# A change to a kernel

A Trainium2 kernel in raw Bass. Each change is traced through the code before it is run; then its result is given, and at the end why.

## The inputs

From the reference program:

~~~python
kernel_name = 'mk_conv_seq_d4_conv_nchw64_r4_4caf64'
~~~

The reference program's inputs, by name, type and shape:

~~~text
x: float32 [8, 16, 64, 64]
L0_conv_gn_w: float32 [16]
L0_conv_gn_b: float32 [16]
L0_conv_gate_w: float32 [16, 16]
L0_conv_gate_b: float32 [16]
L0_conv_upd_w: float32 [16, 16]
L0_conv_upd_b: float32 [16]
L1_conv_w1: float32 [96, 16]
L1_conv_g1: float32 [96]
L1_conv_b1: float32 [96]
L1_conv_m1: float32 [96]
L1_conv_v1: float32 [96]
L1_conv_wd: float32 [96, 1, 3, 3]
L1_conv_g2: float32 [96]
L1_conv_b2: float32 [96]
L1_conv_m2: float32 [96]
L1_conv_v2: float32 [96]
L1_conv_we: float32 [8, 16, 96]
L1_conv_g3: float32 [16]
L1_conv_b3: float32 [16]
L1_conv_m3: float32 [16]
L1_conv_v3: float32 [16]
L1_conv_wr: float32 [8, 16]
L1_conv_br: float32 [8]
L2_conv_w1: float32 [16, 16, 3, 3]
L2_conv_b1: float32 [16]
L2_conv_ow1: float32 [18, 16, 3, 3]
L2_conv_ob1: float32 [18]
L2_conv_g1: float32 [16]
L2_conv_be1: float32 [16]
L2_conv_w2: float32 [16, 16, 3, 3]
L2_conv_b2: float32 [16]
L2_conv_ow2: float32 [18, 16, 3, 3]
L2_conv_ob2: float32 [18]
L2_conv_g2: float32 [16]
L2_conv_be2: float32 [16]
L3_conv_centers1: float32 [16, 144]
L3_conv_gamma1: float32 [16]
L3_conv_beta1: float32 [16]
L3_conv_centers2: float32 [16, 144]
L3_conv_gamma2: float32 [16]
L3_conv_beta2: float32 [16]
~~~

## The kernel

This version passes the check below. Parts that the changes do not touch are left out, as marked.

~~~python
from contextlib import ExitStack
import numpy as np
import concourse.bass as bass
from concourse import mybir
F32 = mybir.dt.float32
I32 = mybir.dt.int32
BF16 = mybir.dt.bfloat16
ALU = mybir.AluOpType
ACT = mybir.ActivationFunctionType
AX = mybir.AxisListType
P = 128
B, C, H, W = 8, 16, 64, 64
N = H * W
CH = 512
NCH = N // CH
PIECE = N // 4
CR = CH // W
HID, NT = 96, B * 96 // P
Q = 32
NG3 = HID // Q
NGRP = B * NG3
E = 8
K = 9
PW = W + 2
# ... lines 25 to 33 left out
WB = [11, 11, 10]
NU = len(WB)
# ... lines 36 to 41 left out
TW = 22
# ... lines 43 to 49 left out
CHUNKS = [(8 * c + 1 if c else 0, min(8 * c + 9, H)) for c in range(NCHUNK)]
# ... lines 51 to 54 left out
REACH = 67
SPAN = REACH + 1
NG = 5
VEC = {}
for name, width in [("gn_w", 1), ("gn_b", 1), ("gate_b", 1), ("upd_b", 1), ("g3", 1), ("b3", 1), ("m3", 1),
# ... lines 60 to 79 stand in the diff
                    ("blkhot", BLK), ("steps", 2 * SPAN + 1), ("rows", BR), ("columns", W), ("ident_q", Q), ("ramp", W),
                    ("minus_q", 1), ("image4", 4), ("limit", 1), ("minus_limit", 1), ("mid", 1)]:
    CONST[name] = (sum(w for _, w in CONST.values()), width)
NCONST = sum(w for _, w in CONST.values())
def constants():
    c = np.zeros((P, NCONST), np.float32)
    p = np.arange(P)
    def put(name, value):
        o, w = CONST[name]
        c[:, o:o + w] = value
    put("ident", p[:, None] == p[None, :])
    put("same_image", p[:, None] // C == p[None, :] // C)
    put("same_channel", p[:, None] % C == p[None, :] % C)
    put("same_pair", p[:, None] // 2 == p[None, :] // 2)
    put("blkhot", p[:, None] % BLK == np.arange(BLK)[None, :])
# ... lines 95 to 112 left out
def build(nc, x, const, entries, vectors, weights, offset_weights, hidden_weights, out):
    with ExitStack() as ctx:
# ... lines 115 to 117 left out
        def place(width, at=None):
            if at is None:
                at = taken[0]
                taken[0] += width
            assert at + width <= SIZE, (at, width)
            return at
        def ap(at, dims, p0=0, pn=P):
            return bass.AP(arena, at + p0 * SIZE, [[SIZE, pn]] + [list(d) for d in dims])
        def cols(at, n, p0=0, pn=P):
            return ap(at, [[1, n]], p0, pn)
        CON = place(NCONST)
        VE = place(NVEC)
        WR = place(NWREP)
        def con(name, i=0, n=None):
            o, w = CONST[name]
            return cols(CON + o + i, w if n is None else n)
# ... lines 134 to 151 stand in the diff
        assert 2 * K * Q <= (2 + NT) * P and K * 64 <= NGRP * Q and 2 * K * Q + K * 64 <= NT * K * Q
        BIG = taken[0]
        T_HID = [place(N) for _ in range(NT)]
        T_PAD = [place(PADN) for _ in range(4)]
        XIN = place(N)
        INS = ER * W
        GS = ER * TW
        RING = 3
# ... lines 160 to 162 left out
        assert (NB - 1) % 3 == 0
        G = IN_AT[2] + INK
        YA = G + RING * 3 * GS
        XA = YA + N
# ... lines 167 to 187 left out
        psum = ctx.enter_context(nc.psum_tensor("psum", [P, 8, CH], F32))
        def ps(bank, off, n, pn=P):
            return psum[0:pn, bank, off:off + n]
# ... lines 191 to 194 left out
        def ap_ps(bank, dims, off=0):
            return bass.AP(psum, bank * CH + off, [[8 * CH, P]] + [list(d) for d in dims])
        def sem(name):
            return ctx.enter_context(nc.semaphore(name))
# ... lines 199 to 204 left out
        s_w0, s_hw, s_wo = sem("gate_weights_ready"), sem("hidden_weights_loaded"), sem("out_weights_ready")
        s_xr0, s_xr1 = [sem("pair_0_spread_0"), sem("pair_0_spread_1")], [sem("pair_1_spread_0"), sem("pair_1_spread_1")]
        s_xr2, s_xr3 = sem("pair_2_spread"), sem("pair_3_spread")
        s_dvd = sem("depthwise_halves_by_vector")
        s_woz = sem("out_weights_cleared")
        s_lz, s_gb, s_lb = sem("scan_resets_written"), sem("layer0_biases_ready"), sem("layer0_bias_products_ready")
        s_gate, s_upd = sem("gate_products_ready"), sem("update_products_ready")
# ... lines 212 to 218 stand in the diff
        s_c1 = sem("hidden_products_ready")
        s_relu = sem("hidden_chunks_written")
        s_clip = sem("hidden_halves_clipped")
        s_dw, s_dwa = sem("depthwise_products_ready"), sem("depthwise_relu_written")
        s_diag = sem("diagonals_ready")
# ... lines 224 to 228 left out
        s_ob = sem("offset_bias_ready")
# ... lines 230 to 256 left out
        HALF = N // 2
        HALF_ROWS = H // 2 + 2
        def dw_bank(step):
            return 0 if (len(TENSOR_HALVES) - 1 - step) % 2 == 0 else 4
        def blocks_before(step):
            return 2 + sum(len(blocks) for blocks in BLOCKS[:step])
# ... lines 263 to 273 stand in the diff
        NBV = 2 * NT + 1 + NG3
        BV = small(NBV)
        BT2 = small(NT)
        S3, B3 = small(1), small(1)
        WDS = small(NT * K)
        XS = small(1)
        FM = small(4 * 4 * 8)
        FMAX = small(8)
        OB = small(2)
        OBQ = small(4)
        COUNT = small(1)
        ENTRY = small(6)
        LAST = small(1)
        C2 = small(2)
        T0, T1, T2, T3, T4, T5 = T_HID
# ... lines 289 to 350 left out
        def _(sp):
# ... lines 352 to 355 left out
            sp.dma_start(cols(CON, NCONST), const).then_inc(s_const, 16)
            sp.dma_start(cols(VE, NVEC), vectors).then_inc(s_vec, 16)
            sp.dma_start(cols(WR, NWREP), weights).then_inc(s_wrep, 16)
            sp.dma_start(cols(W_HID, NT * P), hidden_weights).then_inc(s_hw, 16)
            sp.wait_ge(s_padz, 1)
            for first in (0, W + HALO):
                for r in range(2):
                    sp.dma_start(bass.AP(xt_d.tensor, (r * XQ + first) * 4 * H * C, [[H * C, 4 * HALO], [1, H * C]]),
                                 cols(T_PAD[3], H * C, 0, 4 * HALO)).then_inc(s_zp, 16)
            for pair in (0, 2):
                for ch in range(NCH):
                    sp.wait_ge(s_xsum, ch + 1)
                    sp.dma_start(cols(spread_pair(pair, ch // 4), CH, Q * (ch % 4), Q),
                                 cols(XIN + ch * CH, CH, Q * pair, Q)
                                 ).then_inc(s_xr0[ch // 4] if pair == 0 else s_xr2, 16)
# ... lines 371 to 378 left out
            def arrange_batch(L, n):
                sp.wait_ge(s_ds[min(SLOTS * n + SLOTS, H - 1) // BLK], 64 * (L + 1))
# ... lines 381 to 384 left out
                def taps(ky, at, step, row, rows):
                    for axis in range(2):
                        sp.dma_start(bass.AP(batch_d.tensor, (2 * n * ER + axis * in_rows(n)) * W + at,
                                             [[2 * NB * INS, B], [step, 3], [1, rows * W]]),
                                     bass.AP(off_d.tensor, (axis * B * KP + 3 * (ky + 1)) * N + row * W,
                                             [[KP * N, B], [N, 3], [1, rows * W]])).then_inc(s_ar[n % 4], 16)
# ... lines 391 to 403 left out
            sp.wait_ge(s_c1, NCH * NT)
# ... lines 405 to 436 left out
        def _(dve):
            v = nc.vector
            count = [0]
            def link(ins):
                count[0] += 1
                ins.then_inc(s_v, 1)
                dve.wait_ge(s_v, count[0])
# ... lines 444 to 464 left out
            for ch in range(NCH):
                if ch % 2 == 0:
                    dve.wait_ge(s_x[ch // 2], 16)
                ins = chunk_stats(XIN, ch)
            link(ins)
            channel_stats()
            dve.wait_ge(s_vec, 16)
            v.tensor_scalar(cols(BV, NT), vec("v1", 0, NT), EPS, None, ALU.add)
            v.tensor_scalar(cols(BV + NT, NT), vec("v2", 0, NT), EPS, None, ALU.add)
# ... lines 474 to 479 stand in the diff
                return v.tensor_tensor(ap(at, [[width, B], [1, width]]),
                                       ap(WR + WREP[name][0], [[0, B], [1, width]]),
                                       ap(CON + o, [[C, B], [0, width]]), ALU.mult)
            by_image(W_GATE, "gate", C).then_inc(s_w0, 1)
            by_image(W_UPD, "upd", C).then_inc(s_w0, 1)
            norm_coefficients(0, 2, vec("gn_w"), vec("gn_b"))
            dve.wait_ge(s_coef, 1)
            dve.wait_ge(s_w0, 2)
            v.tensor_scalar(cols(W_GATE_X, P), cols(W_GATE, P), cols(NC_, 1), None, ALU.mult).then_inc(s_w0, 1)
            v.tensor_scalar(cols(W_UPD_X, P), cols(W_UPD, P), cols(NC_, 1), None, ALU.mult).then_inc(s_w0, 1)
            dve.wait_ge(s_lb, 1)
            v.tensor_tensor(cols(UB, 1), ps(7, 1, 1), vec("upd_b"), ALU.add)
            link(v.tensor_tensor(cols(GB, 1), ps(7, 0, 1), vec("gate_b"), ALU.add))
# ... lines 493 to 498 left out
            link(v.tensor_tensor(cols(B2Q + NG3, NG3), cols(SD2, NG3), vec("g2q", 0, NG3), ALU.mult))
# ... lines 500 to 504 left out
            link(v.tensor_tensor(cols(B2Q, NG3), vec("b2q", 0, NG3), cols(B2Q, NG3), ALU.subtract))
# ... lines 506 to 508 left out
            v.tensor_tensor(ap(WDS, [[K, NT], [1, K]]), ap(VE + VEC["wd"][0], [[K, NT], [1, K]]),
                            ap(BN + 2 * NT, [[1, NT], [0, K]]), ALU.mult).then_inc(s_bnc, 1)
            dve.wait_ge(s_gb, 1)
            dve.wait_ge(s_lz, 1)
            for ch in range(NCH):
                at = ch * CH
                dve.wait_ge(s_g_act, ch + 1)
                dve.wait_ge(s_upd, ch + 1)
                v.scalar_tensor_tensor(cols(T0 + at, CH), ps(4 + ch % 4, 0, CH), cols(UB, 1), cols(T3 + at, CH),
                                       ALU.add, ALU.mult).then_inc(s_blend, 1)
                dve.wait_ge(s_blend, ch + 1)
                link(v.tensor_tensor_scan(cols(T4 + at, CH), cols(T1 + at, CH), cols(T0 + at, CH), 0.0, ALU.mult,
                                          ALU.add))
                ins = v.tensor_tensor(ap(T5 + ch * CR, [[1, CR], [H, W]]), ap(T3 + at, [[W, CR], [1, W]]),
                                      ap(T4 + at, [[W, CR], [1, W]]), ALU.mult)
            link(ins)
# ... lines 525 to 545 stand in the diff
                part = cols(T_PAD[t % 4] + first * PW, (end - first) * PW)
                v.tensor_scalar(part, part, 6.0, None, ALU.min).then_inc(s_clip, 1)
            def clip_depthwise(step):
                t, half = TENSOR_HALVES[step]
                dve.wait_ge(s_dwa, 4 * step + 4)
                part = cols(T_HID[t] + half * HALF, HALF)
                v.tensor_scalar(part, part, 6.0, None, ALU.min).then_inc(s_hid, 1)
            def depthwise(t, half, first, end):
                if first == 0:
                    dve.wait_ge(s_clip, 2 * t + 2)
                acc = ap(T_HID[t] + half * HALF, [[W, H // 2], [1, W]])
                for k in range(first, end):
                    tap = ap(T_PAD[t % 4] + (half * H // 2 + k // 3) * PW + k % 3, [[PW, H // 2], [1, W]])
                    weight = cols(WDS + t * K + k, 1)
                    if k == 0:
                        link(v.tensor_scalar(acc, tap, weight, cols(BT2 + t, 1), ALU.mult, ALU.add))
                    else:
                        link(v.scalar_tensor_tensor(acc, tap, weight, acc, ALU.mult, ALU.add))
                if end == K:
# ... lines 565 to 634 stand in the diff
            v.memset(ap(XA + 3 * XW - 2, [[XW, H], [1, 4]]), 0.0)
            link(v.memset(cols(XA + (H + 2) * XW + 2, XN - (H + 2) * XW - 2), 0.0))
            for ch in range(NCH):
                dve.wait_ge(s_projn, ch + 1)
                v.tensor_tensor(xa_rows(ch), ap(PROJ + (ch % 2) * CH, [[W, CR], [1, W]]),
                                ap(XIN + ch * CH, [[W, CR], [1, W]]), ALU.add).then_inc(s_xa, 1)
            def copy_columns(L, g_):
                dve.wait_ge(s_tp, 8 * L + g_ + 1)
                v.tensor_copy(ap(XT + 4 * g_ * C, [[C, 4], [H // 2 * C, B], [1, C]]),
                              ap_ps(g_, [[P, 4], [C, B], [1, C]])).then_inc(s_xtv, 1)
            def bound_offsets(L, m):
# ... lines 646 to 651 left out
                v.tensor_tensor(ap(d1, [[W, 4 * 8], [1, W]], 0, 64), ap(d1, [[W, 4 * 8], [1, W]], 0, 64),
                                ap(CON + CONST["ramp"][0], [[0, 4 * 8], [1, W]], 0, 64), ALU.add).then_inc(s_d1, 1)
            def reach(L, m):
# ... lines 655 to 657 left out
                if m == 3:
                    dve.wait_ge(s_red, 4 * (L + 1))
                    v.tensor_reduce(cols(FMAX, 8), ap(FM, [[1, 8], [8, 16]]), AX.X, ALU.max).then_inc(s_am, 1)
            def batch(L, n):
# ... lines 662 to 665 left out
                for u in range(NU):
                    unit = NU * n + u
                    part = lambda at: ap(at + u * TW, [[W, rows], [1, 2 * WB[u]]])
                    term = lambda d: ap(g_at(unit, d), [[TW, rows], [1, 2 * WB[u]]])
                    dve.wait_ge(s_nd, UNITS * L + unit + 1)
                    v.scalar_tensor_tensor(term(0), term(0), 0.0, part(tx), ALU.min, ALU.mult)
                    v.scalar_tensor_tensor(term(1), term(1), 1.0, part(tx), ALU.subtract, ALU.mult)
                    v.scalar_tensor_tensor(term(2), part(ty), 0.0, part(tx), ALU.min, ALU.mult).then_inc(s_g, 1)
                    if u == 1 and 1 <= n < NB - 1:
                        spread_windows(L, n + 1)
            def spread_windows(L, n):
                c, parts = window_rows(n)
                dve.wait_ge(s_zc[c % 2], 64 * (NCHUNK // 2 * L + c // 2 + 1))
                dve.wait_ge(s_un, UNITS * L + NU * max(n - 1, 0))
                for a, b in parts:
                    for i in range(2):
                        ins = spread_part(v, c, a, b, i)
                ins.then_inc(s_zv, 1)
# ... lines 684 to 700 left out
            def far_block(L):
# ... lines 702 to 727 left out
                v.tensor_tensor(ap(FW, [[C, B], [1, C]]),
                                ap(WR + WREP[f"cw{L}"][0] + kx * C + ky * (3 * C), [[0, B], [1, C]]),
                                ap(CON + CONST["same_image"][0], [[C, B], [0, C]]), ALU.mult).then_inc(s_rw, 1)
# ... lines 731 to 887 left out
        def _(act):
# ... lines 889 to 896 left out
            a.activation(cols(ROUT, 1), con("mid"), ACT.Sigmoid)
            act.wait_ge(s_gb, 1)
            for ch in range(NCH):
                act.wait_ge(s_gate, ch + 1)
                a.activation(cols(T3 + ch * CH, CH), ps(ch % 4, 0, CH), ACT.Sigmoid, bias=cols(GBN, 1), scale=-1.0)
                a.activation(ap(T1 + ch * CH + 1, [[W, CR], [1, W - 1]]), ap_ps(ch % 4, [[W, CR], [1, W - 1]], 1),
                             ACT.Sigmoid, bias=cols(GB, 1)).then_inc(s_g_act, 1)
            act.wait_ge(s_g_act, NCH)
            for ch in range(NCH):
                first = max(ch * CR, 1)
                many = ch * CR + CR - first
                ins = a.activation(ap(T2 + first, [[1, many], [H, W]]), ap(T3 + first * W, [[W, many], [1, W]]),
# ... lines 909 to 914 stand in the diff
                    act.wait_ge(s_zp, 64)
                if t >= 4:
                    act.wait_ge(s_dw, 4 + 4 * max(step for step, part in enumerate(TENSOR_HALVES) if part[0] == t - 4))
                    act.wait_ge(s_dvd, sum(part[0] <= t - 4 for part in VECTOR_HALVES))
                for i in range(4):
                    ch = 4 * half + i
                    act.wait_ge(s_c1, NCH * t + ch + 1)
                    a.activation(pad_rows(T_PAD[t % 4], ch * CR + 1, 1), ap_ps(bank + i, [[W, CR], [1, W]]),
                                 ACT.Relu, bias=cols(BN + NT + t, 1), scale=cols(BN + t, 1)).then_inc(s_relu, 1)
            def depthwise_relu(step):
# ... lines 925 to 940 stand in the diff
            for ch in range(NCH):
                act.wait_ge(s_proj, ch + 1)
                if ch >= 2:
                    act.wait_ge(s_xa, ch - 1)
                a.activation(cols(PROJ + (ch % 2) * CH, CH), ps((ch + 4) % 8, 0, CH), ACT.Identity, bias=cols(B3, 1),
                             scale=cols(S3, 1)).then_inc(s_projn, 1)
            def copy_columns(L, g_):
                act.wait_ge(s_tp, 8 * L + g_ + 1)
                a.activation(ap(XT + 4 * g_ * C, [[C, 4], [H // 2 * C, B], [1, C]]),
                             ap_ps(g_, [[P, 4], [C, B], [1, C]]), ACT.Copy).then_inc(s_xta, 1)
            def copy_offsets(L, m):
# ... lines 952 to 954 left out
                for i in range(4):
                    act.wait_ge(s_cv, 16 * L + 4 * m + i + 1)
                    a.activation(cols(RAW + m % 2 * NATS + i * CH, CH), ps(conv_bank(m) + i, 0, CH), ACT.Identity,
                                 bias=cols(OB + L, 1)).then_inc(s_cve, 1)
            def spread_windows(L, n):
                c, parts = window_rows(n)
                act.wait_ge(s_zc[c % 2], 64 * (NCHUNK // 2 * L + c // 2 + 1))
                act.wait_ge(s_un, UNITS * L + NU * max(n - 1, 0))
                for a, b in parts:
                    for i in (2, 3):
                        ins = nc.scalar.activation(*spread_views(c, a, b, i), ACT.Copy, scale=con("image4", i, 1))
                ins.then_inc(s_za, 1)
            def distances(L, n):
                act.wait_ge(s_in[n % 3], in_count(L, n))
                tx = cols(in_at(n, 0), in_rows(n) * W)
                a.activation(tx, tx, ACT.Abs, bias=con("minus_q")).then_inc(s_u, 1)
            def y_terms(L, unit):
                n, u = divmod(unit, NU)
                if unit >= RING:
                    act.wait_ge(s_un, UNITS * L + unit - RING + 1)
                part = ap(in_at(n, 1) + u * TW, [[W, in_rows(n)], [1, 2 * WB[u]]])
                term = lambda d: ap(g_at(unit, d), [[TW, in_rows(n)], [1, 2 * WB[u]]])
                a.activation(term(0), part, ACT.Copy, scale=-1.0)
                a.activation(term(1), part, ACT.Abs).then_inc(s_nd, 1)
            def copy_samples(L, unit):
                n, u = divmod(unit, NU)
                w, bank = WB[u], unit % 2 * 2
                act.wait_ge(s_un, UNITS * L + unit + 1)
# ... lines 983 to 992 left out
            def copy_rows(L, j):
# ... lines 994 to 996 left out
                for s in range(2):
                    for own, new in row_parts(4 + 2 * (j % 2) + s, s, rho, y, min(GR * j + GR + 1, H) - y):
                        ins = a.activation(own, new, ACT.Copy)
                ins.then_inc(s_yc, 1)
            act.wait_ge(s_ob, 1)
            for L in range(2):
                act.wait_ge(s_xa, NCH * (L + 1))
                copy_offsets(L, 0)
                for g_ in (0, 2, 4, 6):
                    copy_columns(L, g_)
# ... lines 1007 to 1017 stand in the diff
                act.wait_ge(s_xs[1], 64 * (L + 1))
                for unit in range(UNITS):
                    if unit == 2 * NU:
                        for m in range(4):
                            act.wait_ge(s_ds[m], 64 * (L + 1))
                        act.wait_ge(s_red, 4 * (L + 1))
                    copy_samples(L, unit)
                    n, u = divmod(unit, NU)
                    if unit + RING < UNITS:
                        y_terms(L, unit + RING)
                    if u == NU - 1 and n + 2 < NB:
                        distances(L, n + 2)
                        spread_windows(L, n + 2)
# ... lines 1031 to 1035 left out
                for ch in range(NCH):
                    a.activation(cols(YA + ch * CH, CH), cols(YA + ch * CH, CH), ACT.Relu, bias=cols(NC_ + 1, 1),
                                 scale=cols(NC_, 1)).then_inc(s_nrm, 1)
            for L in range(2):
# ... lines 1040 to 1059 left out
                if L == 0:
                    act.wait_ge(s_cz, 1)
                    for i in range(4):
                        a.activation(ap(XP3 + i * PAIRN + PW + 1, [[PW, REGION], [1, W]]),
                                     ap(D3 + 2 * i * CH, [[W, REGION], [1, W]]), ACT.Relu, bias=cols(NC_ + 1, 1),
                                     scale=cols(NC_, 1)).then_inc(s_x3, 1)
                else:
                    for ch in range(NCH):
                        act.wait_ge(s_fin, ch + 1)
                        a.activation(cols(OUT3 + ch * CH, CH), cols(D3 + ch * CH, CH), ACT.Relu,
                                     bias=cols(NC_ + 1, 1)).then_inc(s_res, 1)
        @block.tensor
        def _(pe):
            t_ = nc.tensor
            def group_sums(n, mask):
                pe.wait_ge(s_stat, n + 1)
                t_.matmul(ps(0, 0, 2), con(mask), cols(MV, 2), start=True, stop=True).then_inc(s_grp, 1)
# ... lines 1077 to 1081 left out
            t_.matmul(ps(7, 1, 1), cols(W_UPD, P), cols(NC_ + 1, 1), start=True, stop=True).then_inc(s_lb, 1)
            pe.wait_ge(s_w0, 4)
            for ch in range(NCH):
# ... lines 1085 to 1092 left out
                t_.matmul(ps(4 + ch % 4, 0, CH), cols(W_UPD_X, P), cols(XIN + ch * CH, CH), start=True,
                          stop=True).then_inc(s_upd, 1)
# ... lines 1095 to 1097 left out
            def first_hidden():
                for ch in range(NCH):
                    pe.wait_ge(s_xsum, ch + 1)
                    t_.matmul(ps(dw_bank(ch // 4) + ch % 4, 0, CH), cols(W_HID, P), cols(XIN + ch * CH, CH), start=True,
                              stop=True).then_inc(s_c1, 1)
            def hidden(t, half, bank):
# ... lines 1104 to 1110 left out
                for i in range(4):
                    for j in range(4):
                        pair = (4 * t + j) // (2 * NG3)
                        ins = t_.matmul(ps_q(j, bank + i), cols(W_HID + t * P + Q * j, Q, Q * i, Q),
                                        cols(spread_pair(pair, half), CH, Q * i, Q), start=True, stop=True)
# ... lines 1116 to 1122 stand in the diff
                    pe.wait_ge(s_dwa, 4 * (step - 1))
                if step >= 1:
                    pe.wait_ge(s_relu, 4 * blocks_before(step))
                pe.wait_ge(s_clip, 2 * t + half + 1)
                pending = list(BLOCKS[step])
                for k in range(K):
                    if k == FIRST_TAP:
                        if step >= 1:
# ... lines 1131 to 1139 stand in the diff
                            row = (4 * half + j) * CR + k // 3
                            ins = t_.matmul(ps_q(j, dw_bank(step) + i), cols(W_DIAG + (t * K + k) * Q, Q, Q * i, Q),
                                            ap(T_PAD[t % 4] + row * PW + k % 3, [[PW, CR], [1, W]], Q * i, Q),
                                            start=(k == 0), stop=(k == K - 1))
                            if k == K - 1 and j == 3:
                                ins.then_inc(s_dw, 1)
            def project(half):
                mine = [[n for n in range(2 * NG3 * pair, 2 * NG3 * (pair + 1)) if (n // 4, half) not in VECTOR_HALVES]
                        for pair in range(4)]
                wide = [(part, t, pair) for part, (t, pair, half_) in enumerate(WIDE) if half_ == half]
                for m in range(2 * NG3):
                    for j in range(4):
                        for pair in range(4):
                            n = 2 * NG3 * pair + m
                            if n not in mine[pair]:
                                continue
# ... lines 1156 to 1165 stand in the diff
                            ins = t_.matmul(ps_q(pair, 4 * (1 - half) + j), cols(W_WIDE + part * Q, Q),
                                            cols(T_HID[t] + half * HALF + j * CH, CH), start=False, stop=True)
                        ins.then_inc(s_proj, 1)
            first_hidden()
            pe.wait_ge(s_diag, NT)
            for step in range(len(TENSOR_HALVES)):
                depthwise(step)
            pe.wait_ge(s_wo, 1)
            for half in range(2):
                pe.wait_ge(s_hid, 1 + max(step for step, part in enumerate(TENSOR_HALVES) if part[1] == half))
# ... lines 1176 to 1178 left out
            for L in range(2):
# ... lines 1180 to 1198 left out
                def sample(unit):
                    n, u = divmod(unit, NU)
                    w, bank = WB[u], unit % 2 * 2
                    pe.wait_ge(s_g, UNITS * L + unit + 1)
# ... lines 1203 to 1205 left out
                    if unit >= 2:
                        pe.wait_ge(s_se, UNITS * L + unit - 1)
# ... lines 1208 to 1225 left out
                def contract(j, first=0, end=K):
# ... lines 1227 to 1232 left out
                    for k in range(first, end):
                        for r in range(2):
                            for s in range(2):
                                bank = 4 + 2 * (j % 2) + s
# ... lines 1237 to 1271 left out
                def far_block():
# ... lines 1273 to 1275 left out
                    for ax in range(2):
                        axis = 1 - ax
# ... lines 1278 to 1286 left out
                    t_.matmul(ps(1, 0, BPX), cols(FW, P), cols(FACC, BPX), start=True, stop=True).then_inc(s_rp, 1)
# ... lines 1288 to 1328 left out
            for L in range(2):
# ... lines 1330 to 1338 left out
                group_sums(3 + L, "same_channel")
        @block.gpsimd
        def _(pool):
            g = nc.gpsimd
            g.memset(ap(T1, [[W, H]]), 0.0)
            g.memset(ap(T2, [[H, W]]), 0.0).then_inc(s_lz, 1)
            for buf in T_PAD:
                whole = H * C // PW + 1 if buf == T_PAD[3] else 1
                g.memset(cols(buf, whole * PW + 1), 0.0)
                g.memset(ap(buf + (whole + 1) * PW - 1, [[PW, H - whole], [1, 2]]), 0.0)
                ins = g.memset(cols(buf + (PW - 1) * PW - 1, PW + 1), 0.0)
# ... lines 1350 to 1355 stand in the diff
                pool.wait_ge(s_xta, 4 * L + groups[0])
                pool.wait_ge(s_xtv, 4 * L + groups[1])
                for half in range(2):
                    for r in range(2):
                        g.dma_start(bass.AP(xt_d.tensor, ((r * XQ + HALO) * 4 * H + half * H // 2 + first) * C,
                                             [[4 * H * C, W], [H * C, 4], [1, (end - first) * C]]),
                                     ap(XT + r * 4 * H // 2 * C + first * C, [[H // 2 * C, 4], [1, (end - first) * C]],
                                        64 * half, 64)).then_inc(s_xs[part], 16)
            def load_windows(L, c):
# ... lines 1365 to 1370 left out
                for r in range(2):
                    for blk, many in ((0, NBK - 1), (NBK - 1, 1)):
                        g.dma_start(ap(ZC + c % 2 * ZCS + blk * ZCB, [[ZCB, many], [1, (end - first) * C]], 64 * r, 64),
                                     bass.AP(xt_d.tensor, ((r * XQ + X0[blk]) * 4 * H + first) * C,
                                             [[H * C, 4 * QW], [X0[1] * 4 * H * C, many], [1, (end - first) * C]])
# ... lines 1376 to 1384 left out
                                            [[0, QW // 2], [2 * NB * INS, 4], [1, 2 * in_rows(n) * W]])
                                    ).then_inc(s_in[n % 3], 16)
            for pair in (1, 3):
                for ch in range(NCH):
                    pool.wait_ge(s_xsum, ch + 1)
# ... lines 1390 to 1395 stand in the diff
                store_columns(L, 1)
                load_windows(L, 0)
                load_batch(L, 0)
                load_windows(L, 1)
                load_batch(L, 1)
# ... lines 1401 to 1408 left out
def layout(i):
    f = lambda a: np.ascontiguousarray(np.asarray(a), dtype=np.float32)
# ... lines 1411 to 1413 left out
    def vec(name, value):
        o, w = VEC[name]
        vectors[:, o:o + w] = value.reshape(P, w)
    def wrep(name, value):
        o, w = WREP[name]
        weights[:, o:o + w] = value.reshape(P, w)
    per_channel = lambda a: np.tile(f(a), B)
    for name, key in [("gn_w", "L0_conv_gn_w"), ("gn_b", "L0_conv_gn_b"), ("gate_b", "L0_conv_gate_b"),
# ... lines 1422 to 1425 left out
                      ("beta1", "L3_conv_beta2")]:
        vec(name, per_channel(i[key]))
    by_tile = lambda a: np.tile(f(a), (B,) + (1,) * (f(a).ndim - 1)).reshape(NT, P, -1).transpose(1, 0, 2)
    for name in ("g1", "b1", "m1", "v1", "g2", "b2", "m2", "v2"):
        vec(name, by_tile(i["L1_conv_" + name]))
# ... lines 1431 to 1437 stand in the diff
        ob[1, :, :, :K] = f(i[f"L2_conv_ob{n + 1}"]).reshape(K, 2)[:, 0]
        vec(f"ob{n}", ob)
# ... lines 1440 to 1448 stand in the diff
        w = f(i[f"L2_conv_w{n + 1}"]).reshape(C, C, K)
        samp = offset_weights[n, :, 2 * K * Q:].reshape(2, 4, C, K, 4, C)
        for axis in range(2):
            for b in range(2):
                conv[:, b, :, axis, :, b, :K] = ow[:, 1 - axis].transpose(1, 2, 0)
        for b in range(4):
            samp[:, b, :, :, b, :] = w.transpose(1, 2, 0)
        wrep(f"cw{n}", per_image(w.transpose(1, 2, 0).reshape(C, -1)))
        cen = f(i[f"L3_conv_centers{n + 1}"])
        wrep(f"dt{n}", per_image(cen.reshape(C, C, K).transpose(1, 2, 0).reshape(C, -1)))
        wrep(f"cn{n}", per_image(cen))
    w1 = f(i["L1_conv_w1"])
    hidden_weights = np.zeros((P, NT, 4, Q), np.float32)
    for t in range(NT):
# ... lines 1463 to 1480 left out
~~~

## The check

Each version is built for the chip and then run in the instruction-level simulator with its race detector on. The run must end, and the outputs must be finite and agree with the reference within bounds. A version can fail by a data race, a semaphore race, a deadlock, NaN or inf, wrong values, a read of memory that it has not written, or a refusal by the build. The simulator fills memory that was never written with NaN and refuses most reads of bytes that still belong to an earlier tile.

## Change 1, to the kernel above

~~~diff
--- before.py
+++ after.py
@@ -60,20 +60,20 @@
                     ("v3", 1), ("dg0", 1), ("dbe0", 1), ("db0", 1), ("dg1", 1), ("dbe1", 1), ("db1", 1),
                     ("gamma0", 1), ("beta0", 1), ("gamma1", 1), ("beta1", 1),
                     ("g1", NT), ("b1", NT), ("m1", NT), ("v1", NT), ("g2", NT), ("b2", NT), ("m2", NT),
-                    ("v2", NT), ("wd", NT * K), ("br", E), ("ob0", 1), ("ob1", 1), ("g2q", NG3), ("b2q", NG3),
+                    ("v2", NT), ("wd", NT * K), ("br", 1), ("ob0", 1), ("ob1", 1), ("g2q", NG3), ("b2q", NG3),
                     ("m2q", NG3), ("v2q", NG3)]:
     VEC[name] = (sum(w for _, w in VEC.values()), width)
 NVEC = sum(w for _, w in VEC.values())
 WREP = {}
-for name, width in [("gate", C), ("upd", C), ("wr", E),
+for name, width in [("gate", C), ("upd", C), ("wr", P),
                     ("cw0", K * C), ("cw1", K * C), ("dt0", K * C),
                     ("dt1", K * C), ("cn0", K * C), ("cn1", K * C), ("we", NG3 * E * C)]:
     WREP[name] = (sum(w for _, w in WREP.values()), width)
 NWREP = sum(w for _, w in WREP.values())
-TENSOR_HALVES = ((0, 0), (0, 1), (1, 0), (2, 0), (2, 1), (3, 0), (4, 0), (5, 0), (4, 1))
-VECTOR_HALVES = ((1, 1), (3, 1), (5, 1))
-BLOCKS = (((1, 0), (1, 1)), ((2, 0), (2, 1)), ((3, 0),), ((3, 1),), ((4, 0),), ((4, 1), (5, 0)), ((5, 1),), (), ())
-ROUTE_STEP = 2
+TENSOR_HALVES = ((0, 0), (1, 0), (1, 1), (2, 0), (3, 0), (4, 0), (4, 1), (5, 0), (5, 1))
+VECTOR_HALVES = ((0, 1), (2, 1), (3, 1))
+BLOCKS = (((1, 0), (1, 1)), ((2, 0), (2, 1)), ((3, 0), (3, 1)), ((4, 0), (4, 1)), ((5, 0), (5, 1)), (), (), (), ())
+ROUTE_STEP, MIX_STEP = 7, 8
 FIRST_TAP, SECOND_TAP = 3, 6
 CONST = {}
 for name, width in [("ident", P), ("same_image", P), ("same_channel", P), ("same_pair", P),
@@ -134,18 +134,18 @@
         def vec(name, i=0, n=1, pn=P):
             o, _ = VEC[name]
             return cols(VE + o + i, n, 0, pn)
-        SMALL = place(800)
+        SMALL = place(720)
         small_at = [SMALL]
         def small(n):
             small_at[0] += n
-            assert small_at[0] <= SMALL + 800
+            assert small_at[0] <= SMALL + 720
             return small_at[0] - n
         MATS = place(2 * P + NT * P + NGRP * Q + NT * K * Q)
         W_GATE, W_UPD, W_HID = MATS, MATS + P, MATS + 2 * P
         W_OUT = W_HID + NT * P
         W_WIDE = place(4 * Q)
         W_DIAG = W_OUT + NGRP * Q
-        W_XS, W_WR = W_GATE, W_UPD
+        W_MIX = MATS + 2 * K * Q
         W_GATE_X, W_UPD_X = W_DIAG, W_DIAG + P
         W_CONV = [MATS, W_DIAG]
         W_S64 = [W_OUT, W_DIAG + 2 * K * Q]
@@ -212,7 +212,8 @@
         s_g_act, s_blend = sem("gate_chunks_ready"), sem("update_chunks_ready")
         s_xsum, s_pool_w, s_route, s_rsig = (sem("layer0_ready"), sem("pooled_weights_ready"),
                                              sem("routing_logits_ready"), sem("routing_ready"))
-        s_rl = sem("routing_biased")
+        s_mixw, s_mix, s_wide = (sem("routing_spread_over_channels"), sem("mixed_weights_ready"),
+                                 sem("wide_weights_ready"))
         s_bn, s_bnstd = sem("bn_variance_ready"), sem("bn_deviation_ready")
         s_bnc = sem("bn_coefficients_ready")
         s_padz = sem("hidden_padding_cleared")
@@ -263,11 +264,13 @@
         XR = T_HID[4]
         WIDE = [(t, pair, half) for t, half in VECTOR_HALVES for pair in range(4)
                 if any(n // (2 * NG3) == pair for n in range(4 * t, 4 * t + 4))]
-        assert len(WIDE) == 4
+        assert len(WIDE) <= 4
         def spread_pair(pair, half):
             return XR + (2 * pair + half) * CH
         STAT, MV, GV, NC_ = small(6 * NCH), small(4), small(4), small(4)
-        ROUT, ROUTL = small(B * E), small(B * E)
+        ROUT = small(max(B, C))
+        XSP = small(NCH)
+        W_XS = small(B)
         BN = small(3 * NT)
         B2Q = small(2 * NG3)
         GB, GBN, UB = small(1), small(1), small(1)
@@ -474,6 +477,14 @@
             v.tensor_scalar(cols(BV + 2 * NT + 1, NG3), vec("v2q", 0, NG3), EPS, None, ALU.add)
             v.tensor_scalar(cols(BV + 2 * NT, 1), vec("v3"), EPS, None, ALU.add).then_inc(s_bn, 1)
             dve.wait_ge(s_const, 16)
+            for L in range(2):
+                ins = v.tensor_tensor(cols(OB + L, 1), vec(f"ob{L}"), con("mid"), ALU.add)
+            link(v.memset(cols(OBQ, 4), 0.0))
+            link(ins)
+            for axis in range(2):
+                ins = v.tensor_scalar(cols(OBQ + 2 * axis, 2, 64 * axis, 64), cols(OB, 2, 64 * axis, 64), 0.25, None,
+                                      ALU.mult)
+            ins.then_inc(s_ob, 1)
             dve.wait_ge(s_wrep, 16)
             def by_image(at, name, width):
                 o, _ = CONST["same_image"]
@@ -525,21 +536,9 @@
             dve.wait_ge(s_a, 1)
             link(v.tensor_tensor_scan(cols(T1, N), cols(T2, N), cols(T5, N), 0.0, ALU.mult, ALU.add))
             for ch in range(NCH):
-                v.tensor_tensor(ap(XIN + ch * CH, [[W, CR], [1, W]]), ap(XIN + ch * CH, [[W, CR], [1, W]]),
-                                ap(T1 + ch * CR, [[1, CR], [H, W]]), ALU.add).then_inc(s_xsum, 1)
-            dve.wait_ge(s_bnc, 1)
-            for L in range(2):
-                ins = v.tensor_tensor(cols(OB + L, 1), vec(f"ob{L}"), con("mid"), ALU.add)
-            link(ins)
-            link(v.memset(cols(OBQ, 4), 0.0))
-            for axis in range(2):
-                ins = v.tensor_scalar(cols(OBQ + 2 * axis, 2, 64 * axis, 64), cols(OB, 2, 64 * axis, 64), 0.25, None,
-                                      ALU.mult)
-            ins.then_inc(s_ob, 1)
-            for t in range(NT):
-                v.tensor_tensor(ap(W_DIAG + t * K * Q, [[Q, K], [1, Q]]),
-                                ap(CON + CONST["ident_q"][0], [[0, K], [1, Q]]),
-                                ap(WDS + t * K, [[1, K], [0, Q]]), ALU.mult).then_inc(s_diag, 1)
+                v.tensor_tensor_reduce(ap(XIN + ch * CH, [[W, CR], [1, W]]), ap(XIN + ch * CH, [[W, CR], [1, W]]),
+                                       ap(T1 + ch * CR, [[1, CR], [H, W]]), 1.0, 0.0, ALU.add, ALU.add,
+                                       cols(XSP + ch, 1)).then_inc(s_xsum, 1)
             def clip_hidden(t, half):
                 first, end = (0, HALF_ROWS) if half == 0 else (HALF_ROWS, PW)
                 dve.wait_ge(s_relu, NCH * t + (5 if half == 0 else NCH))
@@ -565,70 +564,48 @@
                     v.tensor_scalar(acc, acc, 0.0, 6.0, ALU.max, ALU.min).then_inc(s_dvd, 1)
             def pool_channels():
                 dve.wait_ge(s_xsum, NCH)
-                link(v.tensor_reduce(cols(XS, 1), cols(XIN, N), AX.X, ALU.add))
-                v.tensor_tensor(ap(W_WR, [[E, B], [1, E]]), ap(WR + WREP["wr"][0], [[0, B], [1, E]]),
-                                ap(CON + CONST["same_image"][0], [[C, B], [0, E]]), ALU.mult)
-                v.tensor_copy(cols(W_XS, P), ap(XS, [[0, P]])).then_inc(s_pool_w, 1)
-            def bias_route():
-                dve.wait_ge(s_route, 1)
-                v.scalar_tensor_tensor(ap(ROUTL, [[E, B], [1, E]]),
-                                       ap_ps(dw_bank(ROUTE_STEP + 1), [[E, B], [1, E]]), 1.0 / N,
-                                       ap(VE + VEC["br"][0], [[0, B], [1, E]]), ALU.mult, ALU.add).then_inc(s_rl, 1)
-            def mix_experts():
+                link(v.tensor_reduce(cols(XS, 1), cols(XSP, NCH), AX.X, ALU.add))
+                v.tensor_scalar(cols(W_XS, B), ap(CON + CONST["same_image"][0], [[C, B]]), cols(XS, 1), None,
+                                ALU.mult).then_inc(s_pool_w, 1)
+            def spread_routing():
                 dve.wait_ge(s_rsig, 1)
-                mixed = T_HID[5]
-                for g_ in range(NG3):
-                    ins = v.tensor_tensor(ap(mixed + g_ * B * E * C, [[E * C, B], [C, E], [1, C]]),
-                                          ap(WR + WREP["we"][0] + g_ * E * C, [[0, B], [C, E], [1, C]]),
-                                          ap(ROUT, [[E, B], [1, E], [0, C]]), ALU.mult)
-                link(ins)
-                dve.wait_ge(s_woz, 1)
-                for g_ in range(NG3):
-                    for odd in range(2):
-                        ins = v.tensor_reduce(ap(W_OUT + (NG3 * odd + g_) * Q + odd * C, [[2 * NG3 * Q, B // 2], [1, C]]),
-                                              ap(mixed + (g_ * B + odd) * E * C, [[2 * E * C, B // 2], [1, C], [C, E]]),
-                                              AX.X, ALU.add)
-                link(ins)
-                for part, n in [(part, n) for part, (t, pair, _) in enumerate(WIDE) for n in range(4 * t, 4 * t + 4)
-                                if n // (2 * NG3) == pair]:
-                    ins = v.tensor_copy(cols(W_WIDE + part * Q, Q, Q * (n % 4), Q), cols(W_OUT + n * Q, Q, Q * (n % 4), Q))
-                ins.then_inc(s_wo, 1)
+                v.tensor_tensor(ap(W_MIX, [[C, B], [1, C]]), ap(CON + CONST["same_channel"][0], [[0, B], [1, C]]),
+                                ap(ROUT, [[1, B], [0, C]]), ALU.mult).then_inc(s_mixw, 1)
             clip_hidden(0, 0)
             clip_hidden(0, 1)
             pool_channels()
+            depthwise(0, 1, 0, 3)
             clip_hidden(1, 0)
+            depthwise(0, 1, 3, 4)
             clip_hidden(1, 1)
-            depthwise(1, 1, 0, 2)
             clip_depthwise(0)
-            depthwise(1, 1, 2, 4)
+            depthwise(0, 1, 4, 8)
             clip_hidden(2, 0)
-            depthwise(1, 1, 4, 6)
+            depthwise(0, 1, 8, K)
+            clip_depthwise(1)
             clip_hidden(2, 1)
-            bias_route()
-            depthwise(1, 1, 6, 8)
-            clip_depthwise(1)
-            depthwise(1, 1, 8, K)
+            depthwise(2, 1, 0, 3)
+            clip_depthwise(2)
             clip_hidden(3, 0)
-            mix_experts()
-            clip_depthwise(2)
+            depthwise(2, 1, 3, 5)
             clip_hidden(3, 1)
+            depthwise(2, 1, 5, 6)
+            clip_depthwise(3)
+            clip_hidden(4, 0)
+            depthwise(2, 1, 6, 8)
+            clip_hidden(4, 1)
+            depthwise(2, 1, 8, K)
+            clip_depthwise(4)
+            clip_hidden(5, 0)
             depthwise(3, 1, 0, 2)
-            clip_depthwise(3)
+            clip_hidden(5, 1)
             depthwise(3, 1, 2, 4)
-            clip_hidden(4, 0)
-            depthwise(3, 1, 4, 6)
-            clip_depthwise(4)
-            depthwise(3, 1, 6, 8)
-            clip_hidden(4, 1)
-            depthwise(3, 1, 8, K)
-            clip_hidden(5, 0)
             clip_depthwise(5)
-            clip_hidden(5, 1)
-            depthwise(5, 1, 0, 3)
+            depthwise(3, 1, 4, 7)
             clip_depthwise(6)
-            depthwise(5, 1, 3, 7)
+            depthwise(3, 1, 7, K)
             clip_depthwise(7)
-            depthwise(5, 1, 7, K)
+            spread_routing()
             clip_depthwise(8)
             dve.wait_ge(s_dw, 4 * len(TENSOR_HALVES))
             v.memset(cols(XA, 2 * XW + 2), 0.0)
@@ -909,6 +886,12 @@
                                    ACT.Identity, bias=1.0, scale=-1.0)
             ins.then_inc(s_a, 1)
             act.wait_ge(s_bnc, 1)
+            act.wait_ge(s_upd, NCH)
+            for t in range(NT):
+                for k in range(K):
+                    ins = a.activation(cols(W_DIAG + (t * K + k) * Q, Q), con("ident_q"), ACT.Copy,
+                                       scale=cols(WDS + t * K + k, 1))
+                ins.then_inc(s_diag, 1)
             act.wait_ge(s_padz, 1)
             def hidden(t, half, bank):
                 if t == 3:
@@ -925,16 +908,23 @@
                 t, half = TENSOR_HALVES[step]
                 for i in range(4):
                     act.wait_ge(s_dw, 4 * step + i + 1)
-                    if t == NT - 1:
-                        act.wait_ge(s_wo, 1)
                     a.activation(cols(T_HID[t] + half * HALF + i * CH, CH), ps(dw_bank(step) + i, 0, CH), ACT.Relu,
                                  bias=cols(B2Q + (4 * t + i) % NG3, 1)).then_inc(s_dwa, 1)
             hidden(0, 0, dw_bank(0))
             hidden(0, 1, dw_bank(1))
             for step in range(len(TENSOR_HALVES)):
                 if step == ROUTE_STEP:
-                    act.wait_ge(s_rl, 1)
-                    a.activation(cols(ROUT, B * E), cols(ROUTL, B * E), ACT.Sigmoid).then_inc(s_rsig, 1)
+                    act.wait_ge(s_route, 1)
+                    a.activation(cols(ROUT, B), ps(dw_bank(step + 1), 0, B), ACT.Sigmoid, bias=vec("br"),
+                                 scale=1.0 / N).then_inc(s_rsig, 1)
+                if step == MIX_STEP:
+                    act.wait_ge(s_mix, 1)
+                    act.wait_ge(s_woz, 1)
+                    for odd in range(2):
+                        ins = a.activation(ap(W_OUT + odd * (NG3 * Q + C), [[2 * NG3 * Q, B // 2], [Q, NG3], [1, C]]),
+                                           ap_ps(dw_bank(step + 1), [[2 * C, B // 2], [P, NG3], [1, C]], odd * C),
+                                           ACT.Copy)
+                    ins.then_inc(s_wo, 1)
                 for t, half in BLOCKS[step]:
                     hidden(t, half, dw_bank(step + 1))
                 depthwise_relu(step)
@@ -1007,11 +997,10 @@
                 copy_offsets(L, 1)
                 copy_offsets(L, 2)
                 distances(L, 0)
-                for unit in range(RING - 1):
+                for unit in range(RING):
                     y_terms(L, unit)
+                spread_windows(L, 0)
                 copy_offsets(L, 3)
-                y_terms(L, RING - 1)
-                spread_windows(L, 0)
                 distances(L, 1)
                 spread_windows(L, 1)
                 act.wait_ge(s_xs[0], 64 * (L + 1))
@@ -1116,7 +1105,14 @@
                     ins.then_inc(s_c1, 1)
             def route(bank):
                 pe.wait_ge(s_pool_w, 1)
-                t_.matmul(ps(bank, 0, B * E), cols(W_XS, P), cols(W_WR, B * E), start=True, stop=True).then_inc(s_route, 1)
+                t_.matmul(ps(bank, 0, B), cols(WR + WREP["wr"][0], P), cols(W_XS, B), start=True,
+                          stop=True).then_inc(s_route, 1)
+            def mix_experts(bank):
+                pe.wait_ge(s_mixw, 1)
+                for g_ in range(NG3):
+                    ins = t_.matmul(ps(bank, g_ * P, P), cols(WR + WREP["we"][0] + g_ * P, P), cols(W_MIX, P),
+                                    start=True, stop=True)
+                ins.then_inc(s_mix, 1)
             def depthwise(step):
                 t, half = TENSOR_HALVES[step]
                 if step >= 2:
@@ -1131,9 +1127,10 @@
                             pe.wait_ge(s_dwa, 4 * step)
                         if step == ROUTE_STEP:
                             route(dw_bank(step + 1))
-                    if k == SECOND_TAP and step == ROUTE_STEP:
-                        pe.wait_ge(s_rl, 1)
-                    if pending and k == (SECOND_TAP if step == ROUTE_STEP or len(pending) < len(BLOCKS[step]) else FIRST_TAP):
+                    if k == SECOND_TAP and step == MIX_STEP:
+                        pe.wait_ge(s_rsig, 1)
+                        mix_experts(dw_bank(step + 1))
+                    if pending and k == (SECOND_TAP if len(pending) < len(BLOCKS[step]) else FIRST_TAP):
                         hidden(*pending.pop(0), dw_bank(step + 1))
                     for i in range(4):
                         for j in range(4):
@@ -1156,10 +1153,11 @@
                             t, i = divmod(n, 4)
                             ins = t_.matmul(ps_q(pair, 4 * (1 - half) + j), cols(W_OUT + n * Q, Q, Q * j, Q),
                                             cols(T_HID[t] + half * HALF + i * CH, CH, Q * j, Q), start=(n == mine[pair][0]),
-                                            stop=(not wide and m == 2 * NG3 - 1))
+                                            stop=(m == 2 * NG3 - 1 and pair not in [pair_ for _, _, pair_ in wide]))
                         if m == 2 * NG3 - 1 and not wide:
                             ins.then_inc(s_proj, 1)
                 if wide:
+                    pe.wait_ge(s_wide, 1)
                     pe.wait_ge(s_dvd, len(VECTOR_HALVES))
                     for j in range(4):
                         for part, t, pair in wide:
@@ -1350,6 +1348,13 @@
             ins.then_inc(s_padz, 1)
             g.memset(cols(W_WIDE, 4 * Q), 0.0)
             g.memset(cols(W_OUT, NGRP * Q), 0.0).then_inc(s_woz, 1)
+            def fill_wide_weights():
+                pool.wait_ge(s_wo, 1)
+                pool.wait_ge(s_woz, 1)
+                for part, n in [(part, n) for part, (t, pair, _) in enumerate(WIDE) for n in range(4 * t, 4 * t + 4)
+                                if n // (2 * NG3) == pair]:
+                    ins = g.tensor_copy(cols(W_WIDE + part * Q, Q, Q * (n % 4), Q), cols(W_OUT + n * Q, Q, Q * (n % 4), Q))
+                ins.then_inc(s_wide, 1)
             def store_columns(L, part):
                 first, end = ((0, 20), (20, 32))[part]
                 groups = (3, 2) if part == 0 else (4, 4)
@@ -1390,6 +1395,7 @@
                     g.dma_start(cols(spread_pair(pair, ch // 4), CH, Q * (ch % 4), Q),
                                 cols(XIN + ch * CH, CH, Q * pair, Q)
                                 ).then_inc(s_xr1[ch // 4] if pair == 1 else s_xr3, 16)
+            fill_wide_weights()
             pool.wait_ge(s_zp, 64)
             for L in range(2):
                 store_columns(L, 0)
@@ -1431,7 +1437,7 @@
     vec("wd", by_tile(f(i["L1_conv_wd"]).reshape(HID, K)))
     for name in ("g2", "b2", "m2", "v2"):
         vec(name + "q", np.tile(f(i["L1_conv_" + name]).reshape(NG3, Q).T, (P // Q, 1)))
-    vec("br", np.tile(f(i["L1_conv_br"]), (P, 1)))
+    vec("br", np.repeat(f(i["L1_conv_br"]), C))
     for n in (0, 1):
         ob = np.zeros((2, 2, 2, KP), np.float32)
         ob[0, :, :, :K] = f(i[f"L2_conv_ob{n + 1}"]).reshape(K, 2)[:, 1]
@@ -1440,9 +1446,8 @@
     per_image = lambda a: np.tile(f(a), (B, 1))
     wrep("gate", per_image(f(i["L0_conv_gate_w"]).T))
     wrep("upd", per_image(f(i["L0_conv_upd_w"]).T))
-    wrep("wr", per_image(f(i["L1_conv_wr"]).T))
-    wrep("we", np.tile(f(i["L1_conv_we"]).transpose(2, 0, 1).reshape(NG3, Q, E * C).transpose(1, 0, 2).reshape(Q, -1),
-                       (P // Q, 1)))
+    wrep("wr", np.repeat(per_image(f(i["L1_conv_wr"]).T), C, axis=1))
+    wrep("we", np.tile(f(i["L1_conv_we"]).reshape(E * C, NG3, 1, Q), (1, 1, P // Q, 1)))
     for n in (0, 1):
         ow = f(i[f"L2_conv_ow{n + 1}"]).reshape(K, 2, C, K)
         conv = offset_weights[n, :, :2 * K * Q].reshape(P // Q, 2, C, 2, K, 2, KP)
~~~

### Trace

1. Hunks in order.
- Tables: `br` becomes width 1 and `wr` width P. TENSOR_HALVES, VECTOR_HALVES, BLOCKS, ROUTE_STEP=7 and MIX_STEP=8 change.
- Arena: SMALL is 720, W_MIX is MATS+576, and W_XS moves into SMALL with XSP.
- Semaphores: `s_rl` goes; `s_mixw`, `s_mix`, `s_wide` come.
- Vector: OB/OBQ move earlier, the layer-0 sum becomes `tensor_tensor_reduce`, the diagonals leave, the expert mixing is replaced by `spread_routing`, and the clip/depthwise order changes.
- Scalar: it writes W_DIAG, applies the sigmoid straight from PSUM, and copies mixed weights from PSUM to W_OUT. `spread_windows(L, 0)` moves before `copy_offsets(L, 3)`.
- Tensor: new `route` and `mix_experts`, moved waits, stop flags, a wait on `s_wide`.
- GpSimd: `fill_wide_weights`. Host: new `br`, `wr`, `we` layouts.

2. Does the routing arithmetic hold? `wr` is `np.repeat(..., C, axis=1)`, so its column is e*16+c'. W_XS[p,b] is XS[p] where p//16==b. The product at partition e*16+c', column b, is the sum over c of wr[e,c]·xs[b,c]. `br` is repeated C times, matching those partitions, with scale 1/N. Correct.

3. Does the mixing hold? W_MIX[p, b*16+c] is (p%16==c)·ROUT[p,b]. `we` as [128, 3, 4, 32] makes 384 columns, equal to NG3*E*C. Output g at [j*32+q, b*16+c] is the mixed weight for hidden row g*32+q. The copy for b=2k+odd lands at W_OUT+(3b+g)*32+odd*16, the old place. Three starts fill columns 0 to 383 of one bank, and none accumulates later. The Trainium skill says a start clears bits, not data, so earlier outputs survive.

4. Is W_MIX free? It covers MATS+576 to +703, inside W_HID tiles 2 and 3. The last hidden products belong to BLOCKS[4]. Vector writes W_MIX after `s_rsig`, which follows `s_route`, a tensor increment of step 7. Those reads come first.

5. Can Scalar overwrite W_DIAG while W_GATE_X or W_UPD_X is in use? `act.wait_ge(s_upd, NCH)` needs all 8 update products. The gate products were also waited for, one by one, in the sigmoid loop. Each tile's last activation increments `s_diag`, giving 6, and tensor waits for NT=6. Closed.

6. WIDE: (0,1) gives n=0..3, pair 0; (2,1) gives 8..11, pair 1; (3,1) gives 12..15, pair 2. That is three parts, within 4*Q columns. In half 1, `mine` is [4,5], [6,7], [16,17] and [18..23]. Every pair has a first member and its start. Pairs 0 to 2 stop at the wide product, pair 3 at m=5. `fill_wide_weights` waits for `s_wo` and `s_woz`; SBUF to SBUF copies are legal on GpSimd.

7. Buffer reuse: T_PAD[0] for t=4 needs `s_dvd` of 1, supplied by `depthwise(0, 1, 8, K)` after `clip_hidden(2, 0)`. The relu for (2,0) is in Scalar step 1, while (4,0) is in step 3. No cycle. For t=5, `s_dw` must reach 4+4*2=12, available before BLOCKS[4]. T_HID[4] is first overwritten in step 5, after the spread inputs in it were consumed.

8. Banks by step: `dw_bank(s)` is 0 when (8-s) is even. Step 0 uses 0, step 4 uses 0, step 7 uses 4, step 8 uses 0. At step 7, k=3, tensor waits `s_dwa` 28, then `route(dw_bank(8))` writes bank 0, columns 0 to 7. Scalar's step 6 reads of bank 0 are done by then. The write side is ordered.

9. Who reads that result, and what keeps it until then? Scalar runs `a.activation(cols(ROUT, B), ps(dw_bank(step + 1), 0, B), ...)`, reading bank 0, after `s_route` 1. Completion raises `s_rsig`. Tensor next overwrites bank 0 at step 8, k=0, i=0, all columns. Does any wait put the sigmoid before that write?

10. Tensor's waits between route and that write are these. In step 7, taps 3 to 8, `pending` is empty and SECOND_TAP waits only for MIX_STEP, so there is none. At step 8 entry: `s_dwa` 4*(8-1)=28, meaning steps 0 to 6; `s_relu` 4*blocks_before(8)=4*12=48, met by the hidden relus ending in Scalar step 4; `s_clip` 2*5+1+1=12, met by `clip_hidden(5, 1)`. The sigmoid follows step 6's relus in Scalar's queue, so none of these includes it.

11. Later waits come too late. `s_dwa` 32 would cover the sigmoid through Scalar's step 7 relus, but stands at k=3 of step 8. `pe.wait_ge(s_rsig, 1)` stands at k=6. Taps 0, 1 and 2 have already issued 48 matmuls into banks 0 to 3, sixteen a tap. The removed code had `pe.wait_ge(s_rl, 1)` at k=6 of ROUTE_STEP itself, before that bank's next use; its replacement sits one step later.

12. Could a transitive path help through Vector? `clip_hidden(5, 1)` precedes `spread_routing`, and Vector's `s_rsig` wait comes after `clip_depthwise(7)`. `s_clip` 12 therefore carries nothing about `s_rsig`. The depthwise function's waits are printed in full around these lines, so no unseen line sits in it. Scalar read and tensor write meet in bank 0, same partitions, columns 0 to 7. The Trainium skill (PSUM) requires semaphore guarding by bank and quadrant between engines.

13. The mix bank: bank 4 is written at step 8, k=6, after `s_dwa` 32 cleared step 7's reads. Project half 0 writes banks 4 to 7 only after `s_wo`, raised by Scalar's last copy. This one is ordered, unlike route. Waits form no cycle: route, sigmoid, step 7 relu, spread, mix and copy proceed in turn.

14. Forecast: the arithmetic and progress look sound. The certain gap is the sigmoid's read of bank 0 against step 8's first matmul. In time the read probably finishes during step 7's remaining taps, so values would likely stay right, but no semaphore orders the pair and a race detector should report it.

Verdict before the run: it fails with a data race (chance of passing: 10 in 100).

### Result

The version failed with a data race.

~~~text
PsumBankConflict: PSUM bank conflict (core 0): PE WRITE(psum) and the earlier Activation READ(psum) both use PSUM bank 0, partitions 0-31, and nothing orders them: the earlier instruction is Activation instruction #158 and engine PE is only synchronized with Activation instructions through #157.
Prior Instruction I-3035 : ACT Activation wait:S[routing_logits_ready]>=1 out=[dt.float32@arena_set+2440:[[53200, 128], [1, 8]]] in=[dt.float32@psum_set:[[4096, 128], [1, 8]], dt.float32@arena_set+957:[[53200, 128], [1, 1]], 0.000244140625, 0] func=ActivationFunctionType.Sigmoid  update:S[routing_ready]++1
Current Instruction I-5537 :  PE Matmult wait:S[hidden_halves_clipped]>=12 out=[dt.float32@psum_set:[[4096, 32], [1, 512]]] in=[dt.float32@arena_set+37792:[[53200, 32], [66, 8], [1, 64]], dt.float32@arena_set+6332:[[53200, 32], [1, 32]]] start_tensor_calc=True stop_tensor_calc=False tile_size=(32, 32) tile_position=(0, 0) 
~~~

## Trying a fix

Steps 9 to 11 found this. I-3035, Activation #158, is the sigmoid on columns 0 to 7 of bank 0; I-5537 is step 8's first matmul, waiting `hidden_halves_clipped` for 12, while PE knows Activation only through #157. The `s_rsig` wait must move from step 8 into ROUTE_STEP, at SECOND_TAP, after `route`.

~~~diff
--- before.py
+++ after.py
@@ -1128,6 +1128,7 @@
                         if step == ROUTE_STEP:
                             route(dw_bank(step + 1))
+                    if k == SECOND_TAP and step == ROUTE_STEP:
+                        pe.wait_ge(s_rsig, 1)
                     if k == SECOND_TAP and step == MIX_STEP:
-                        pe.wait_ge(s_rsig, 1)
                         mix_experts(dw_bank(step + 1))
                     if pending and k == (SECOND_TAP if len(pending) < len(BLOCKS[step]) else FIRST_TAP):
~~~

The tensor queue passes `s_rsig` at tap 6 of step 7, before any step 8 matmul. Progress holds: `route` is issued at tap 3, and the sigmoid follows step 6's relus, already covered by `s_dwa` 28. Bank 4 at step 8 is ordered by `s_dwa` 32, then `s_mix` and `s_wo`. No count or space changes. The remaining risk is a later fault in the wide products, GpSimd copies or the moved `spread_windows`, whose surroundings are partly left out. Chance of passing: 82 in 100.

The patched version passed the check.

The patched version passed the check; it was not run on a chip. The patch cures the fault: the sigmoid's completion now precedes step 8's first matmul. "The `s_rsig` wait must move ... into ROUTE_STEP" is too strong: the head of step 8, ahead of tap 0, would also do. The chosen place gives up letting taps 6 to 8 of step 7 run beside the sigmoid. No hunk was tested alone.

## Why change 1 failed

The rule is in the Trainium skill's PSUM page: accesses by two engines need a semaphore guard by bank and quadrant. Before the change, Vector read the routing product, and tensor's `s_rl` wait in ROUTE_STEP kept the bank for that read.

By that page an actual overlap raises `PSUM_COLLISION` and can corrupt the read, so the chip is exposed. Step 7's taps 3 to 8 lie between, so an overlap needs a late sigmoid (not run).

The trace in hindsight. The forecast was right. Steps 9 to 11 decided it, and step 12 closed the path through Vector. The result settles whether some other wait ordered the pair: none did. The patched version, which differs only in where `s_rsig` is awaited, supports steps 2, 3, 6, 7 and 13 on the simulator: arithmetic, stop flags, progress and the mix bank. Step 14's view that the values would likely stay right was not tested on its own.

To carry over. When a change makes another engine read a PSUM bank directly where a copy and its wait stood before, check that waits, direct or through another engine, put that read before the matmul engine's next write to the same quadrants of the bank, not merely before the matmuls that use the reader's result.
